# A change to a kernel

A Trainium2 kernel in raw Bass. Each change is traced through the code before it is run; then its result is given, and at the end why.

## The inputs

From the reference program:

~~~python
kernel_name = 'mk_decoder_postln_d1_seqx_r4_8337d4'
~~~

The reference program's inputs, by name, type and shape:

~~~text
x: float32 [16, 256, 256]
ctx_1024: float32 [16, 256, 256]
L0_attn_Wk: float32 [256, 256]
L0_attn_Wq: float32 [256, 256]
L0_attn_Wv: float32 [256, 256]
L0_attn_Wo: float32 [256, 256]
L0_attn_bo: float32 [256]
L0_attn_kln_g: float32 [16]
L0_attn_kln_b: float32 [16]
L0_attn_qln_g: float32 [16]
L0_attn_qln_b: float32 [16]
L0_xattn_Wq: float32 [256, 256]
L0_xattn_bq: float32 [256]
L0_xattn_Wk: float32 [256, 256]
L0_xattn_bk: float32 [256]
L0_xattn_Wv: float32 [256, 256]
L0_xattn_bv: float32 [256]
L0_xattn_Wo: float32 [256, 256]
L0_xattn_bo: float32 [256]
L0_ffn_router_w: float32 [8, 256]
L0_ffn_w1: float32 [8, 512, 256]
L0_ffn_b1: float32 [8, 512]
L0_ffn_w2: float32 [8, 256, 512]
L0_ffn_b2: float32 [8, 256]
~~~

## The kernel

This version passes the check below. Parts that the changes do not touch are left out, as marked.

~~~python
from contextlib import ExitStack
from itertools import count as counting
import numpy as np
import concourse.bass as bass
from concourse import mybir
F32 = mybir.dt.float32
BF16 = mybir.dt.bfloat16
I32 = mybir.dt.int32
ALU = mybir.AluOpType
ACT = mybir.ActivationFunctionType
AX = mybir.AxisListType
P = 128
B, T, E, H = 16, 256, 256, 16
D = E // H
NT = T // P
KC = E // P
N = B * T
NE, F, TOPK = 8, 512, 2
FC = F // P
EPS = 1e-5
GRP = 4
NG = H // GRP
PADDED = 32
STRIPS = P // PADDED
MASKED = -1e30
LOWEST = -3e38
MAGIC = 0x5F3759DF - 2 ** 31
REGION = N + P
PADS = NE * REGION
ROW = 272
COL_CW, COL_ID = E, E + NE
TILES = (TOPK * N - P) // P + NE
# ... lines 33 to 38 stand in the diff
SUM_AT, LAY_AT = 2, 3
SCORE_AT, MAXT_AT, EXP_AT, WEIGH_AT = 8, 12, 13, 14
OUT_AT, PROJECT_AT, MOMENTS_AT, ROOT_AT, LN_AT = 18, 19, 21, 23, 24
LOGITS_AT = 25
LATE = BLOCKS - 4
# ... lines 44 to 46 left out
ROUTED = NT * max(BATCHES.values())
# ... lines 48 to 56 left out
MEASURE_AT = {0: 45, 1: 49, 2: 53, 3: 57, 4: 61, 5: 65}
ROOTS_AT = {0: 49, 1: 53, 2: 57, 3: 61, 4: 65}
SCALE_ROWS_AT = {0: 54, 1: 58, 2: 62, 3: 66, 4: 69}
# ... lines 60 to 65 left out
def block_at(q, at):
    n, rest = divmod(q - at, 4)
    return n if rest == 0 and 0 <= n < BLOCKS else None
# ... lines 69 to 75 left out
def crossed(n):
    return n >= B
def ring_places():
    jobs = []
    def place(name, n, only=True):
        if n is not None and only:
            jobs.append((name, n))
    for q in range(QUARTERS):
        r = q % 4
        if r == 0:
            place("maxT", block_at(q, MAXT_AT))
        elif r == 2:
            place("o0", block_at(q, OUT_AT))
        elif r == 3:
            place("onT", block_at(q, PROJECT_AT))
        place("pv", group_at(q, WEIGH_AT))
        if r == 0:
            place("qk0", block_at(q, QK_AT))
            n = block_at(q, LN_AT)
            place("x2T", n, n is not None and crossed(n))
# ... lines 96 to 107 stand in the diff
            place("wo", block_at(q, PROJECT_AT))
            place("rank", routed_at(q, RANK_AT))
        if q == FRONT_TURNED:
            place("table", 0)
    place("table", 1)
    return {job: i for i, job in enumerate(jobs)}
RING = ring_places()
def decoder_block(nc, x, xT, ctxT, wqk_self, wv_self, wo_self, wq_x, wk_x, wv_x, wo_x, bo_self, bo_x,
                  gains, shifts, bq_x, bk_x, bv_x, rope, router, w1, b1, w2, b2, consts, tables, out):
    p_dram = nc.dram_tensor("p_dram", (TOPK * N + 2 * NE * P, E), F32, kind="Internal").ap()
    xs_dram = nc.dram_tensor("xs_dram", (PADS + NE * P, ROW), F32, kind="Internal").ap()
    with ExitStack() as ctx:
        def sb(name, shape, dt=F32):
            return ctx.enter_context(nc.sbuf_tensor(name, shape, dt))
        def sem(name):
            return ctx.enter_context(nc.semaphore(name))
        def sems(name, n):
            return [sem(f"{name}_{p}") for p in range(n)]
        def apart(eng):
            eng.sem_inc(passed, 1)
        ident = sb("ident", [P, P])
        identb = sb("identb", [P, P], BF16)
        strips = sb("strips", [P, STRIPS, P], BF16)
        trib = sb("trib", [P, P], BF16)
        onesb = sb("onesb", [P, P], BF16)
        small = sb("small", [P, 256])
        w_self = sb("w_self", [P, KC * 4 * E])
        w_qk = w_self[:, 0:KC * 2 * E].rearrange("p (c e) -> p c e", c=KC)
        w_v = w_self[:, KC * 2 * E:KC * 3 * E].rearrange("p (c e) -> p c e", c=KC)
        w_o = w_self[:, KC * 3 * E:KC * 4 * E].rearrange("p (c e) -> p c e", c=KC)
        wx_q = sb("wx_q", [P, KC, E])
        wx_k = sb("wx_k", [P, KC, E])
# ... lines 140 to 146 stand in the diff
        cs = sb("cs", [P, 2, NT, 2, D])
        rb = sb("rb", [P, NT, 2 * E])
        rw = sb("rw", [P, KC, NE])
        w2s = sb("w2s", [P, FC, NE, E])
        rows_all = sb("rows_all", [P, N // P, ROW])
# ... lines 152 to 155 left out
        pT = sb("pT", [P, 2, GRP, NT * T])
        vaug = sb("vaug", [P, 4, NT, H, PADDED])
        oT = sb("oT", [P, 2, NG, T])
        qkn = sb("qkn", [P, 2, NT, 2 * E])
        sq = sb("sq", [P, NT, 2 * E])
# ... lines 161 to 167 left out
        part = sb("part", [P, 2, 3, GRP, NG])
# ... lines 169 to 171 left out
        vv = sb("vv", [P, 4 + 64])
# ... lines 173 to 181 left out
        ohb = sb("ohb", [P, ROUTED + 1, NE], BF16)
# ... lines 183 to 190 left out
        zrow = sb("zrow", [P, ROW])
# ... lines 192 to 216 left out
        ye = sq[:].rearrange("p t e -> p (t e)")[:, 0:OUT_BUFFERS * E].rearrange("p (a e) -> p a e", a=OUT_BUFFERS)
# ... lines 218 to 221 left out
        hpre = qkn[:, 0]
        hact = qkn[:, 1]
        def halves(group):
# ... lines 225 to 227 left out
            elif group < 3:
                flat, first = vflat[:, 2 * NT * H * PADDED:], 2
            elif group < 7:
                flat, first = rows_all[:].rearrange("p t e -> p (t e)"), 3
# ... lines 232 to 235 left out
        cst = pflat[:, 0:3 * P].rearrange("p (a t) -> p a t", a=3)
        bqk = spare[:, 0:2 * E].rearrange("p (q e) -> p q e", q=2)
        turned_bias = spare[:, 512:512 + 2 * E].rearrange("p (q e) -> p q e", q=2)
        bv = spare[:, 1024:1024 + E]
        bvT = spare[:, 1280:1280 + E].rearrange("p (c t) -> p c t", c=KC)
        gb = pflat[:, 1536:1536 + 2 * NT * 2 * D].rearrange("p (a t q d) -> p a t q d", a=2, t=NT, q=2)
        gp = pflat[:, 1792:1792 + 4 * P].rearrange("p (j h d) -> p j h d", j=4, d=D)
        wm = pflat[:, 2816:2816 + 64]
        columns4 = pflat[:, 3072:3072 + 4 * P].rearrange("p (j t) -> p j t", j=STRIPS)
        PS = ctx.enter_context(nc.psum_tensor("PS", [P, 4096], F32))
        def bank(k):
            return PS[:, k * 512:(k + 1) * 512]
# ... lines 248 to 258 stand in the diff
        xin_in, xb_in = sems("xin_in", 2), sems("xb_in", 2)
        ring_filled = [sem("ring_filled_0"), sem("ring_filled_1")]
        ring_drained = [sem("ring_drained_0"), sem("ring_drained_1")]
        squared, head_var = sem("squared"), sem("head_var")
        chain_link, scaled = sem("chain_link"), sem("scaled")
        eps_ready, log_ready, seeded = sem("eps_ready"), sem("log_ready"), sem("seeded")
        rope_link, summed, roped = sem("rope_link"), sem("summed"), sem("roped")
        scores_pe, max_a, max_b = sem("scores_pe"), sem("max_a"), sem("max_b")
        combined, max_in = sem("combined"), sems("max_in", NG)
        scoresT_pe, exp_a, exp_b = sem("scoresT_pe"), sem("exp_a"), sem("exp_b")
        masked = sem("masked")
        rec_ready = sem("rec_ready")
        xb_ready, y_link = sem("xb_ready"), sem("y_link")
        shift_ready, row_ready = sem("shift_ready"), sem("row_ready")
        router_link, gap_ready, odds_ready = sem("router_link"), sem("gap_ready"), sem("odds_ready")
        hot_ready, cw_ready, rank_ready = sem("hot_ready"), sem("cw_ready"), sem("rank_ready")
        place_ready, place_link, prob_ready = sem("place_ready"), sem("place_link"), sem("prob_ready")
        scattered_front, scattered_rest = sem("scattered_front"), sem("scattered_rest")
        moe_in, biases_in = sem("moe_in"), sem("biases_in")
        table_link, table_ready = sem("table_link"), sem("table_ready")
        columns_ready, measured = sem("columns_ready"), sem("measured")
        pads_out = sem("pads_out")
        rows_in = sems("rows_in", ROW_BUFFERS)
        w1_in = sems("w1_in", W1_BUFFERS)
        xsT_pe, xsT_ready, h_pe, hpre_ready = sem("xsT_pe"), sem("xsT_ready"), sem("h_pe"), sem("hpre_ready")
        hact_ready, y_pe = sem("hact_ready"), sem("y_pe")
        biased, rowid_ready = sem("biased"), sem("rowid_ready")
        stored = sems("stored", OUT_BUFFERS)
# ... lines 287 to 293 stand in the diff
        pcol = small[:, 16:17]
        idcol = small[:, 17:18]
        jrow = small[:, 32:32 + N // P]
        tri8 = small[:, 128:192].rearrange("p (e f) -> p e f", e=NE)
# ... lines 298 to 302 left out
        def ring_slot(job):
            return bank(6 + RING[job] % 2)
# ... lines 305 to 313 left out
        def await_drained(eng, job):
            eng.wait_ge(drained_by(job), RING[job] // 2 + 1)
        def columns(normed, ended):
            lo = 2 if ended is not None else 4
            hi = 4 + 64 if normed is not None and not crossed(normed) else 4
            return (lo, hi) if hi > lo else None
        def tile_rows(n, t):
            return rows_all[:, (n % B) * NT + t, 0:E]
# ... lines 322 to 351 left out
        def _(sp):
            def load_xin(n):
                if n is None:
                    return
                if n >= 2:
                    await_filled(sp, ("v", n - 2))
                src = (ctxT if crossed(n) else xT).rearrange("(c p) n -> p c n", p=P)
                s = n % B
                sp.dma_start(xin[:, n % 2], src[:, :, s * T:(s + 1) * T]).then_inc(xin_in[n % 2], 16)
            def load_xb(n):
                if n is None or crossed(n):
                    return
                if n >= 2:
                    await_drained(sp, ("wo", n - 2))
                src = x.rearrange("(n p) e -> p n e", p=P)
                sp.dma_start(xb[:, n % 2], src[:, n * NT:(n + 1) * NT, :]).then_inc(xb_in[n % 2], 16)
            def lay_max(n):
                if n is None:
                    return
                await_drained(sp, ("maxT", n))
                for g in range(NG):
                    first = D if g < 2 else 0
                    sp.dma_start(qkT[first:P:PADDED, n % 3, 0, g], nmaxT[g:H:NG, :]).then_inc(max_in[g], 16)
            def lay_pads(n):
                first = 2 * (n - 2)
                if n == 2:
                    sp.wait_ge(zrow_ready, 1)
                for k in range(first, first + 2):
                    if not 0 <= k < PADS // (CHUNKS * P):
                        continue
                    dst = xs_dram[k * CHUNKS * P:(k + 1) * CHUNKS * P, :].rearrange("(a p) w -> p a w", p=P)
                    sp.dma_start(dst, zrow[:].unsqueeze(1).to_broadcast([P, CHUNKS, ROW])).then_inc(pads_out, 16)
                if n == 2:
                    dst = xs_dram[PADS:PADS + NE * P, :].rearrange("(a p) w -> p a w", p=P)
                    sp.dma_start(dst, zrow[:].unsqueeze(1).to_broadcast([P, NE, ROW])).then_inc(pads_out, 16)
            def load_first(j):
                if j >= TILES:
                    return
                e = expert_of(sp, j)
                if j == 2:
                    sp.wait_ge(scoresT_pe, NG * (BLOCKS - 2))
                if j >= W1_BUFFERS:
                    sp.wait_ge(h_pe, j - W1_BUFFERS + 1)
                sp.dma_start(w1_buffer(j), w1[:, :, bass.ds(e, 1), :].rearrange("p c o f -> p c (o f)")
                             ).then_inc(w1_in[j % W1_BUFFERS], 16)
            def load_rows(j):
                if j >= TILES:
                    return
                if j == FRONT:
                    sp.wait_ge(scattered_rest, 16 * TOPK * (N - FRONT_TOKENS) // P)
                await_table(sp, j)
                start = sp.value_load(table_of(j)[:, 1, j:j + 1], min_val=0, max_val=PADS + NE * P - P)
                if j >= ROW_BUFFERS:
# ... lines 405 to 414 stand in the diff
                             (wx_v[:], wv_x), (wx_o[:], wo_x), (bo[:, 1], bo_x), (bqk[:, 0], bq_x),
                             (bqk[:, 1], bk_x), (bv, bv_x), (cs[:], rope), (rw[:], router)):
                sp.dma_start(dst, src).then_inc(late_in, 16)
            for q in range(QUARTERS):
                lay_max(block_at(q, MAXT_AT))
                n = block_at(q, V_AT - 7)
                if n is not None and n >= 2:
                    load_xin(n)
# ... lines 423 to 426 left out
                if q == TILES_AT - 2:
                    await_filled(sp, ("pv", (BLOCKS - 3, NG - 1)))
                    sp.wait_ge(pads_out, PADS_DONE)
                    sp.wait_ge(scattered_front, 16 * TOPK * (FRONT_TOKENS // P))
# ... lines 431 to 434 left out
                if n == B + 3:
                    await_filled(sp, ("wo", B - 1))
                    sp.dma_start(b2s, b2).then_inc(biases_in, 16)
                if n == B - 2:
                    for c in range(FC):
                        src = b1[0:1, :, c * P:(c + 1) * P].rearrange("o e (p u) -> p e (o u)", u=1)
                        sp.dma_start(b1T[:, :, c:c + 1], src, allow_slow_non_contiguous=True
                                     ).then_inc(biases_in, 16)
            def fetch_group(group):
                if group == 0:
                    await_filled(sp, ("pv", (BLOCKS - 1, NG - 1)))
                for o in range(OUT_BUFFERS):
                    sp.wait_ge(stored[o], 16 * stored_by(DONE_BY[group], o))
                n, r0 = NORM_GROUPS[group], P * sum(NORM_GROUPS[:group])
                src = p_dram[0:TOPK * N, :].rearrange("(k n) e -> k n e", k=TOPK)[:, r0:r0 + n * P, :]
# ... lines 450 to 452 left out
            def send_group(group):
                n, r0 = NORM_GROUPS[group], P * sum(NORM_GROUPS[:group])
                sp.wait_ge(normed, group + 1)
# ... lines 456 to 472 left out
            sp.wait_ge(out_done, 16 * GROUPS)
        @block.tensor
        def _(pe):
            def score(u):
# ... lines 477 to 480 left out
                if g == 0:
                    await_drained(pe, ("qT", n))
                    await_drained(pe, ("kT", n))
# ... lines 484 to 491 left out
                if not cross:
                    if k == 0:
                        pe.wait_ge(mask_ready, 1)
# ... lines 495 to 539 left out
            def weigh(u):
# ... lines 541 to 545 left out
                if g == 0:
                    await_drained(pe, ("v", n))
# ... lines 548 to 589 left out
            def project_qk(n, t):
# ... lines 591 to 593 left out
                if t == 0:
# ... lines 595 to 597 left out
                    if crossed(n):
                        await_drained(pe, ("x1T", n))
# ... lines 600 to 611 left out
            def project_v(n):
# ... lines 613 to 615 left out
                if n == 0:
                    pe.wait_ge(mid_in, 16 * N_MID)
# ... lines 618 to 624 left out
            def turn_qk(name, n, qk):
                if n is None:
                    return
                job = (name, n)
                if crossed(n):
                    pe.wait_ge(roped, n - B + 1)
                else:
                    pe.wait_ge(scaled, n + 1)
                await_room(pe, job)
                for c in range(KC):
                    for t in range(NT):
                        e0 = qk * E + c * P
                        ins = pe.transpose(ring_slot(job)[:, c * T + t * P:c * T + (t + 1) * P],
                                           qkn[:, n % 2, t, e0:e0 + P], ident[:])
                ins.then_inc(filled_by(job), 1)
            def turn_o(n, t):
# ... lines 641 to 643 left out
                await_drained(pe, ("pv", (n, NG - 1)))
# ... lines 645 to 649 left out
            def turn_on(n):
# ... lines 651 to 653 left out
                await_drained(pe, ("o0", n))
                await_drained(pe, ("o1", n))
# ... lines 656 to 661 left out
            def project_o(n):
# ... lines 663 to 665 left out
                await_drained(pe, ("onT", n))
# ... lines 667 to 673 left out
            def rate(n):
                if n is None or not crossed(n):
                    return
                job = ("logits", n)
                await_drained(pe, ("x2T", n))
# ... lines 679 to 684 left out
            def count_tokens(n):
# ... lines 686 to 692 left out
                hot = ohb[:].rearrange("p j e -> p (j e)")
                pe.matmul(o[:, 0:(nt + 1) * NE], trib[:], hot[:, 0:(nt + 1) * NE], start=True, stop=False,
                          skip_group_check=True)
                for d in range(1, nt + 1):
                    ins = pe.matmul(o[:, d * NE:(nt + 1) * NE], onesb[:], hot[:, 0:(nt + 1 - d) * NE],
                                    start=False, stop=(d == nt), skip_group_check=True)
                ins.then_inc(filled_by(job), 1)
            def prepare_gains():
                pe.wait_ge(gp_ready, 1)
                for j in range(4):
                    ins = pe.transpose(bank(0)[:, j * P:(j + 1) * P], gp[:, j].rearrange("p h d -> p (h d)"),
                                       ident[:])
                ins.then_inc(gp_pe, 1)
# ... lines 706 to 717 stand in the diff
                job = ("table", which)
                pe.wait_ge(columns_ready, 3 * (which + 1))
                await_room(pe, job)
                for i in range(3):
                    ins = pe.transpose(ring_slot(job)[:, i * P:(i + 1) * P], wide[:, i, :], ident[:])
                ins.then_inc(filled_by(job), 1)
            def moe_bank(n, j):
                return bank(2 * n + j % 2)
            def turn_tile(j):
# ... lines 727 to 734 left out
                for c in range(KC):
                    ins = pe.transpose(moe_bank(0, j)[:, c * P:(c + 1) * P],
                                       rows[:, j % ROW_BUFFERS, c * P:(c + 1) * P], ident[:])
# ... lines 738 to 754 left out
            def second_layer(j):
# ... lines 756 to 761 left out
                if j >= 2:
                    pe.wait_ge(biased, j - 1)
                for c in range(FC):
                    w = w2s[:, c, bass.ds(e, 1), :].rearrange("p o f -> p (o f)")
# ... lines 766 to 776 stand in the diff
                if r == 0:
                    turn_max(block_at(q, MAXT_AT))
                elif r == 2:
                    turn_o(block_at(q, OUT_AT), 0)
                elif r == 3:
                    turn_on(block_at(q, PROJECT_AT))
                if q >= NG * BLOCKS + SCORE_AT:
# ... lines 784 to 788 left out
                first_layer(q - TILES_AT - 1)
                turn_tile(q - TILES_AT)
                if r == 0:
                    project_qk(block_at(q, QK_AT), 0)
# ... lines 793 to 813 stand in the diff
                second_layer(q - TILES_AT - 2)
            for j in range(EARLY, TILES + 2):
                first_layer(j - 1)
                turn_tile(j)
# ... lines 818 to 821 left out
        def _(act):
# ... lines 823 to 832 left out
            def drain_x1T(n):
                if n is None or not crossed(n):
# ... lines 835 to 837 left out
                if n > B:
                    await_filled(act, ("qk1", n - 1))
                act.activation(x1T[:].rearrange("p c t -> p (c t)"), ring_slot(job), ACT.Copy
                               ).then_inc(drained_by(job), 1)
            def drain_x2T(n):
                if n is None or not crossed(n):
# ... lines 844 to 859 left out
            def weights(u, half):
# ... lines 861 to 869 left out
                src = ST_HALF[half].rearrange("p (i c) -> p i c", i=2)[:, :, 0:wide]
# ... lines 871 to 882 left out
            def drain_qk(n, t):
# ... lines 884 to 887 left out
                if t == 0 and n >= 2:
                    await_filled(act, ("kT", n - 2))
                act.activation(qkn[:, n % 2, t, :], ring_slot(job), ACT.Copy).then_inc(drained_by(job), 1)
            def drain_v(n):
# ... lines 892 to 895 left out
                if n == 0:
                    act.wait_ge(pool_ready, N_POOL)
                if n >= 4:
                    await_filled(act, ("pv", (n - 4, NG - 1)))
                act.activation(vaug[:, n % 4, :, :, 0:D],
                               ring_slot(job).rearrange("p (t h d) -> p t h d", t=NT, d=D), ACT.Copy
                               ).then_inc(drained_by(job), 1)
            def drain_turned(name, n, qk):
                if n is None:
                    return
                job = (name, n)
                await_filled(act, job)
                if n >= 3:
                    act.wait_ge(scoresT_pe, NG * (n - 2))
                if n == 0:
                    act.wait_ge(gv_ready, 1)
                for b in range(2):
                    dst = qkT[:, n % 3, qk, 2 * b:2 * b + 2, :].rearrange("p g t -> p (g t)")
                    if crossed(n):
                        factor, term = within[:, b:b + 1], beyond[:, b:b + 1] if qk else none[:]
                    else:
# ... lines 917 to 924 stand in the diff
                if n >= 1:
                    act.wait_ge(head_var, n)
                act.activation(sq[:].rearrange("p t e -> p (t e)"), qkn[:, n % 2].rearrange("p t e -> p (t e)"),
                               ACT.Square, scale=float(D) ** -0.5).then_inc(squared, 1)
            n_seed = counting(1)
            def seed_roots(normed, ended):
# ... lines 931 to 936 left out
                if at[1] > 4:
                    act.wait_ge(head_var, normed + 1)
# ... lines 939 to 943 left out
                act.activation(chain[:, 0, c], vv[:, c], ACT.Ln, bias=eps[:, 0:1]).then_inc(log_ready, 1)
                act.wait_ge(log_ready, i)
                act.activation(chain[:, 1, c], chain[:, 0, c], ACT.Exp, scale=-0.5).then_inc(seeded, 1)
            def normalise(n):
# ... lines 948 to 950 left out
                for t in range(NT):
                    ins = act.activation(tile_rows(n, t), y[:, n % 2, t, :], ACT.Identity, bias=shift[:, t:t + 1],
                                         scale=chain[:, 1, 2 + t:3 + t])
# ... lines 954 to 960 left out
            def turn_out(j):
                if not 0 <= j < TILES:
                    return
                if j == 0:
                    await_filled(act, ("qk1", BLOCKS - 1))
# ... lines 966 to 968 left out
                act.activation(xsT[:, j % 2], bank(j % 2)[:, 0:E], ACT.Copy
# ... lines 970 to 977 left out
            for q in range(QUARTERS):
# ... lines 979 to 982 left out
                elif r == 2:
                    square(block_at(q, SQUARE_AT))
                elif r == 3:
                    seed_roots(block_at(q, CHAIN_AT), block_at(q, ROOT_AT))
                    drain_onT(block_at(q, PROJECT_AT))
                drain_pv(group_at(q, WEIGH_AT))
                weights(group_at(q, EXP_AT), 0)
                weights(group_at(q, EXP_AT), 1)
                if r == 0:
# ... lines 992 to 1007 stand in the diff
                                     scale=ls[:, group % 4, 1, i:i + 1])
                if i == NORM_GROUPS[group] - 1:
                    ins.then_inc(normed, 1)
            for j in range(EARLY - 1, TILES):
                turn_out(j + 1)
                gelu(j)
                place = group_step(j, SCALE_ROWS_AT, 2)
                if place is not None:
                    group, step = place
# ... lines 1017 to 1019 left out
            def seed_group(group):
# ... lines 1021 to 1023 left out
                act.activation(t0, moments[:, group % 4, 0:n, 1], ACT.Ln, bias=eps[:, 1:2]).then_inc(tail_log, 1)
                act.wait_ge(tail_log, i)
                act.activation(yy, t0, ACT.Exp, scale=-0.5).then_inc(tail_seeded, 1)
# ... lines 1027 to 1033 left out
            normalise_group(ENDING[0])
            seed_group(ENDING[2])
            normalise_group(ENDING[1])
            normalise_group(ENDING[2])
            seed_group(ENDING[3])
# ... lines 1039 to 1067 stand in the diff
            dve.wait_ge(mid_in, 16 * N_MID)
            for a in range(2):
# ... lines 1070 to 1075 stand in the diff
                dve.memset(begun[:, 0], 0.0)
                dve.tensor_scalar(tokid[:], jrow, float(P), pcol, ALU.mult, ALU.add
                                  ).then_inc(init_link, 1)
                dve.wait_ge(init_link, next(n_init))
                dve.tensor_scalar(zrow[:, COL_ID:COL_ID + NE], iota8, float(P), idcol, ALU.mult, ALU.add
                                  ).then_inc(init_link, 1)
# ... lines 1082 to 1103 stand in the diff
                    return
                n, g = u
                if half == 0:
                    dve.wait_ge(scores_pe, NG * n + g + 1)
                    if g == 0 and n >= 2:
                        await_filled(dve, ("maxT", n - 2))
                src = S_HALF[half].rearrange("p (i c) -> p i c", i=2)
                i0 = 2 * half
                if crossed(n):
                    dst = part[:, n % 2, 0:2, i0:i0 + 2, g].rearrange("p b i -> p i b")
                    src = src.rearrange("p i (b k) -> p i b k", b=2)
                else:
                    dst = part[:, n % 2, :, i0:i0 + 2, g].rearrange("p b i -> p i b")
                    src = src[:, :, 0:P + T].rearrange("p i (b k) -> p i b k", b=3)
                dve.tensor_reduce(dst, src, AX.X, ALU.max, negate=True).then_inc((max_a, max_b)[half], 1)
            def combine(n):
                if n is None or crossed(n):
# ... lines 1121 to 1126 left out
            def take_roots(normed, ended):
# ... lines 1128 to 1136 left out
                dve.scalar_tensor_tensor(out=t1, in0=vv[:, c], scalar=EPS, in1=t0, op0=ALU.add, op1=ALU.mult
# ... lines 1138 to 1142 left out
                if ended is not None:
                    if ended >= 1:
                        dve.wait_ge(row_ready, ended)
                    dve.scalar_tensor_tensor(out=shift[:], in0=vv[:, 0:2], scalar=-1.0, in1=chain[:, 1, 2:4],
                                             op0=ALU.mult, op1=ALU.mult).then_inc(shift_ready, 1)
            def scale_heads(n):
                if n is None or crossed(n):
                    return
                for t in range(NT):
# ... lines 1152 to 1159 stand in the diff
                                  ).then_inc(head_var, 1)
            def rotate(n, t):
                if n is None or not crossed(n):
                    return
                job = (("qk0", "qk1")[t], n)
                await_filled(dve, job)
                await_filled(dve, ("kT", n - 2))
                if n > B:
                    dve.wait_ge(summed, 2 * (n - 1 - B) + t + 1)
                else:
                    dve.wait_ge(head_var, B)
                src = ring_slot(job).rearrange("p (q h d) -> p q h d", q=2, d=D)
                a = qkn[:, n % 2, t].rearrange("p (q h d) -> p q h d", q=2, d=D)
                s = sq[:, t].rearrange("p (q h d) -> p q h d", q=2, d=D)
                h = D // 2
                def table(j, lo, hi):
                    return cs[:, j, t, :, lo:hi].unsqueeze(2).to_broadcast([P, 2, H, hi - lo])
                dve.tensor_tensor(a, src, table(0, 0, D), ALU.mult)
                dve.tensor_tensor(s[:, :, :, 0:h], src[:, :, :, h:D], table(1, 0, h), ALU.mult)
                dve.tensor_tensor(s[:, :, :, h:D], src[:, :, :, 0:h], table(1, h, D), ALU.mult
                                  ).then_inc(drained_by(job), 1)
            def sum_turn(n, t):
                if n is None or not crossed(n):
                    return
                await_drained(dve, (("qk0", "qk1")[t], n))
                dve.tensor_tensor(qkn[:, n % 2, t], qkn[:, n % 2, t], sq[:, t], ALU.add).then_inc(summed, 1)
            def lay_out(n):
                if n is None or not crossed(n):
# ... lines 1188 to 1194 left out
            def divide(n, t):
# ... lines 1196 to 1200 left out
                dve.reciprocal(rec[:, t, :], m[:, :, D]).then_inc(rec_ready, 1)
# ... lines 1202 to 1204 left out
                dve.tensor_tensor(on[:, t, :].rearrange("p (i b d) -> p b i d", b=2, d=D),
                                  m[:, :, 0:D].rearrange("p (b i) d -> p b i d", b=2),
                                  bc(rec[:, t, :].rearrange("p (b i) -> p b i", b=2), D), ALU.mult).then_inc(drained_by(job), 1)
# ... lines 1208 to 1217 left out
            def moments_of(n):
                if n is None:
                    return
                await_drained(dve, ("wo", n))
# ... lines 1222 to 1224 left out
                for t in range(NT):
                    dve.bn_aggr(vv[:, t:t + 3:2], bst[:, t, :]).then_inc(y_link, 1)
                    dve.wait_ge(y_link, next(n_y))
            def take_logits(n):
# ... lines 1229 to 1237 left out
                await_drained(dve, job)
            def best(src, k, nt):
                rev_t = rev[:].unsqueeze(1).to_broadcast([P, nt, NE])
                hit = sel[:, 0:nt, 0, :]
                dve.tensor_reduce(top[:, k, 0:nt], src, AX.X, ALU.max).then_inc(router_link, 1)
                dve.wait_ge(router_link, next(n_route))
                dve.tensor_tensor(hit, src, bc(top[:, k, 0:nt], NE), ALU.is_ge).then_inc(router_link, 1)
# ... lines 1245 to 1247 left out
                dve.tensor_reduce(first[:, k, 0:nt], hit, AX.X, ALU.max).then_inc(router_link, 1)
# ... lines 1249 to 1285 left out
            def take_ranks(n):
# ... lines 1287 to 1298 left out
                await_drained(dve, job)
# ... lines 1300 to 1345 left out
            def widen_columns(which):
                if which == 1:
                    await_drained(dve, ("table", 0))
# ... lines 1349 to 1358 left out
            def take_table(which):
# ... lines 1360 to 1366 left out
                await_drained(dve, job)
                dve.sem_inc(table_ready, 1)
            def add_first_bias(j):
# ... lines 1370 to 1372 left out
                if j == 0:
                    dve.wait_ge(biases_in, 16 * (FC + 1))
                    await_filled(dve, ("kT", BLOCKS - 1))
# ... lines 1376 to 1403 left out
            for q in range(QUARTERS):
# ... lines 1405 to 1407 left out
                if r == 0:
                    take_ranks(routed_at(q, PLACE_AT))
                    maxima(group_at(q, SCORE_AT), 0)
                    maxima(group_at(q, SCORE_AT), 1)
# ... lines 1412 to 1414 left out
                elif r == 1:
                    maxima(group_at(q, SCORE_AT), 0)
                    maxima(group_at(q, SCORE_AT), 1)
# ... lines 1418 to 1421 left out
                elif r == 2:
                    maxima(group_at(q, SCORE_AT), 0)
                    divide(block_at(q, OUT_AT), 0)
                    maxima(group_at(q, SCORE_AT), 1)
# ... lines 1426 to 1431 left out
                else:
                    maxima(group_at(q, SCORE_AT), 0)
                    maxima(group_at(q, SCORE_AT), 1)
                    combine(block_at(q, MAXT_AT - 1))
                    take_roots(block_at(q, CHAIN_AT), block_at(q, ROOT_AT))
                    lay_out(block_at(q, LAY_AT))
# ... lines 1438 to 1447 stand in the diff
                elif q == FRONT_COUNTED:
                    count_front()
                elif q == FRONT_ORDERED:
                    order_tiles(1)
# ... lines 1452 to 1496 left out
            def add_halves_at(j):
                place = group_step(j, MEASURE_AT)
                if place is not None:
                    add_halves(*place)
            def measure_at(j):
                place = group_step(j, MEASURE_AT)
                if place is not None:
                    measure_rows(*place)
                place = group_step(j, ROOTS_AT)
# ... lines 1506 to 1553 left out
        def _(pool):
            pool.memset(vaug[:], 1.0).then_inc(pool_ready, 1)
            def prepare_rope(step):
# ... lines 1557 to 1563 left out
                if step == 0:
                    pool.wait_ge(late_in, 16 * N_LATE)
# ... lines 1566 to 1579 left out
            def add_bias(n):
                if n is None:
                    return
                if crossed(n):
                    s = n - B
                    pool.wait_ge(row_ready, s + 1)
                    await_drained(pool, ("wo", n - 2))
                    src = rows_all[:, s * NT:(s + 1) * NT, 0:E]
                    if n == B:
                        pool.wait_ge(bo_ready, 1)
                else:
                    pool.wait_ge(xb_in[n % 2], 16 * (n // 2 + 1))
                    src = xb[:, n % 2]
# ... lines 1593 to 1640 left out
            def scatter(q):
                for last in BATCHES:
# ... lines 1643 to 1652 left out
                    u = group_at(q + 1, SCORE_AT)
                    if u is not None:
                        pool.wait_ge(scores_pe, NG * u[0] + u[1] + 1)
                    for c in range(2 * j, ends):
                        apart(pool)
                        pool.indirect_dma_start(
                            out=xs_dram,
                            out_offset=bass.IndirectOffsetOnAxis(ap=posi[:, batch_index(last), c:c + 1], axis=0),
                            in_=rows_all[:, t0 + c // TOPK, :], in_offset=None
# ... lines 1662 to 1671 left out
            for q in range(QUARTERS):
# ... lines 1673 to 1675 left out
                mask(group_at(q, EXP_AT), 0)
                mask(group_at(q, EXP_AT), 1)
                combine_weights(routed_at(q, RANK_AT))
                find_places(routed_at(q, PLACE_AT))
# ... lines 1680 to 1686 stand in the diff
                store_tile(j)
def shape_constants():
    ident = np.eye(P, dtype=np.float32)
    later = np.triu(np.ones((P, P), np.float32), 1)
    cst = np.stack([ident, later * np.float32(MASKED), later], axis=1)
    small = np.zeros((P, 256), np.float32)
    small[:, 0:8] = np.arange(NE)
    small[:, 8:16] = np.arange(NE) * REGION
    small[:, 16] = np.arange(P)
    small[:, 17] = np.arange(P) + N
    small[:, 32:32 + TILES] = np.arange(TILES)
    small[:, 128:192] = np.tril(np.ones((NE, NE), np.float32)).reshape(-1)
    inv = (1.0 / np.float32(10000.0) ** (np.arange(0, D, 2, dtype=np.float32) / np.float32(D))).astype(np.float32)
    ang = np.arange(T, dtype=np.float32)[:, None] * inv
    ang = np.concatenate([ang, ang], 1)
    sign = np.concatenate([-np.ones(D // 2), np.ones(D // 2)]).astype(np.float32)
    rope = np.stack([np.cos(ang), np.sin(ang) * sign]).astype(np.float32)
    rope = rope.reshape(2, NT, P, 1, D).transpose(2, 0, 1, 3, 4)
    rope = np.concatenate([rope * np.float32(D ** -0.5), rope], axis=3)
    return cst, small, np.ascontiguousarray(rope)
def kernel(**inputs):
# ... lines 1708 to 1714 left out
    def qk(q, k):
        return np.broadcast_to(np.stack([q, k]), (P, NT, 2, D))
    cst, small, rope = shape_constants()
# ... lines 1718 to 1752 left out
~~~

## The check

Each version is built for the chip and then run in the instruction-level simulator with its race detector on. The run must end, and the outputs must be finite and agree with the reference within bounds. A version can fail by a data race, a semaphore race, a deadlock, NaN or inf, wrong values, a read of memory that it has not written, or a refusal by the build. The simulator fills memory that was never written with NaN and refuses most reads of bytes that still belong to an earlier tile.

## Change 1, to the kernel above

~~~diff
--- before.py
+++ after.py
@@ -33,6 +33,7 @@
 ROW_BUFFERS, OUT_BUFFERS, W1_BUFFERS = 7, 3, 4
 ROWS_AHEAD, W1_AHEAD = 4, 2
 CHUNKS = 11
+WARM = 32
 BLOCKS = 2 * B
 QK_AT, V_AT, SQUARE_AT, VAR_AT, CHAIN_AT, SCALE_AT = 0, 2, 2, 2, 3, 4
 TURN_X1, TURN_Q, TURN_K = -1, 5, 6
@@ -96,12 +97,14 @@
         elif r == 1:
             n = block_at(q, LOGITS_AT)
             place("logits", n, n is not None and crossed(n))
+            place("qT", block_at(q, TURN_Q), q < SCORE_AT)
             place("qk1", block_at(q, QK_AT + 1))
-            place("qT", block_at(q, TURN_Q))
+            place("qT", block_at(q, TURN_Q), q >= SCORE_AT)
         elif r == 2:
             place("o1", block_at(q, OUT_AT))
+            place("kT", block_at(q, TURN_K), q < SCORE_AT)
             place("v", block_at(q, V_AT))
-            place("kT", block_at(q, TURN_K))
+            place("kT", block_at(q, TURN_K), q >= SCORE_AT)
         else:
             n = block_at(q, TURN_X1)
             place("x1T", n, n is not None and crossed(n))
@@ -140,7 +143,6 @@
         wx_v = sb("wx_v", [P, KC, E])
         wx_o = sb("wx_o", [P, KC, E])
         bo = sb("bo", [P, 2, E])
-        gv = sb("gv", [P, 4])
         gvb = sb("gvb", [P, 2, 2, 2])
         within, beyond, none = sb("within", [P, 2]), sb("beyond", [P, 2]), sb("none", [P, 1])
         eps = sb("eps", [P, 2])
@@ -248,11 +250,12 @@
         S_BANK, ST_BANK = (2, 3, 0, 1), (2, 3, 4, 5)
         S_HALF, ST_HALF = (PS[:, 1024:2048], PS[:, 0:1024]), (PS[:, 1024:2048], PS[:, 2048:3072])
         passed = sem("passed")
-        early_in, mid_in, late_in = sem("early_in"), sem("mid_in"), sem("late_in")
+        weights_in, early_in, mid_in, late_in = sem("weights_in"), sem("early_in"), sem("mid_in"), sem("late_in")
+        warm_ready, square_link = sem("warm_ready"), sem("square_link")
         ident_ready, centered = sem("ident_ready"), sem("centered")
         mask_laid, mask_pe, mask_ready = sem("mask_laid"), sem("mask_pe"), sem("mask_ready")
         init_link, pool_ready, zrow_ready = sem("init_link"), sem("pool_ready"), sem("zrow_ready")
-        gp_ready, gp_pe, gv_taken, gv_ready = sem("gp_ready"), sem("gp_pe"), sem("gv_taken"), sem("gv_ready")
+        gp_ready, gp_pe, gv_ready = sem("gp_ready"), sem("gp_pe"), sem("gv_ready")
         rope_ready = sem("rope_ready")
         bvT_pe, bvT_ready = sem("bvT_pe"), sem("bvT_ready")
         vbias_pe, bo_ready, bias_link = sem("vbias_pe"), sem("bo_ready"), sem("bias_link")
@@ -287,7 +290,7 @@
         halves_in, added = sems("halves_in", GROUPS), sem("added")
         moments_ready, tail_log, tail_seeded = sem("moments_ready"), sem("tail_log"), sem("tail_seeded")
         norm_link, norm_ready, normed, out_done = sem("norm_link"), sem("norm_ready"), sem("normed"), sem("out_done")
-        N_EARLY, N_MID, N_LATE, N_POOL = 2, 4, 12, 1
+        N_EARLY, N_MID, N_LATE, N_POOL = 1, 4, 12, 1
         PADS_DONE = 16 * (PADS // (CHUNKS * P) + 1)
         iota8 = small[:, 0:8]
         iota8_region = small[:, 8:16]
@@ -405,10 +408,10 @@
                     sp.wait_ge(rowid_ready, j - ROW_BUFFERS + 1)
                 sp.dma_start(rows[:, j % ROW_BUFFERS, :], xs_dram[bass.ds(start, P), :]
                              ).then_inc(rows_in[j % ROW_BUFFERS], 16)
+            sp.dma_start(w_qk, wqk_self).then_inc(weights_in, 16)
+            load_xin(0)
             sp.dma_start(cst, consts).then_inc(early_in, 16)
-            sp.dma_start(w_qk, wqk_self).then_inc(early_in, 16)
-            load_xin(0)
-            for dst, src in ((small[:], tables), (w_v, wv_self), (gb[:, 0], gains), (gb[:, 1], shifts)):
+            for dst, src in ((gb[:, 0], gains), (gb[:, 1], shifts), (small[:], tables), (w_v, wv_self)):
                 sp.dma_start(dst, src).then_inc(mid_in, 16)
             load_xin(1)
             for dst, src in ((w_o, wo_self), (bo[:, 0], bo_self), (wx_q[:], wq_x), (wx_k[:], wk_x),
@@ -706,12 +709,12 @@
             def turn_bias():
                 pe.wait_ge(late_in, 16 * N_LATE)
                 for c in range(KC):
-                    ins = pe.transpose(bank(1)[:, c * P:(c + 1) * P], bv[:, c * P:(c + 1) * P], ident[:])
+                    ins = pe.transpose(bank(4)[:, c * P:(c + 1) * P], bv[:, c * P:(c + 1) * P], ident[:])
                 ins.then_inc(bvT_pe, 1)
             def fold_bias():
                 pe.wait_ge(bvT_ready, 1)
                 for c in range(KC):
-                    ins = pe.matmul(bank(4)[:, 0:E], bvT[:, c, :], wx_o[:, c, :], start=(c == 0),
+                    ins = pe.matmul(bank(5)[:, 0:E], bvT[:, c, :], wx_o[:, c, :], start=(c == 0),
                                     stop=(c == KC - 1))
                 ins.then_inc(vbias_pe, 1)
             def turn_table(which):
@@ -766,11 +769,15 @@
                     ins = pe.matmul(moe_bank(2, j)[:, 0:E], hact[:, j % 2, c * P:(c + 1) * P], w,
                                     start=(c == 0), stop=(c == FC - 1))
                 ins.then_inc(y_pe, 1)
-            pe.wait_ge(ident_ready, 1)
-            pe.wait_ge(mask_laid, 1)
-            for j in range(STRIPS):
-                ins = pe.transpose(bank(5)[:, j * P:(j + 1) * P], columns4[:, j, :], ident[:])
-            ins.then_inc(mask_pe, 1)
+            def lay_strips():
+                pe.wait_ge(ident_ready, 1)
+                pe.wait_ge(mask_laid, 1)
+                for j in range(STRIPS):
+                    ins = pe.transpose(bank(5)[:, j * P:(j + 1) * P], columns4[:, j, :], ident[:])
+                ins.then_inc(mask_pe, 1)
+            pe.wait_ge(warm_ready, 1)
+            for j in range(WARM):
+                pe.matmul(bank(4)[:, 0:P], onesb[:], onesb[:], start=True, stop=True)
             for q in range(QUARTERS):
                 r = q % 4
                 score(group_at(q, SCORE_AT))
@@ -793,21 +800,28 @@
                     turn_x2(block_at(q, LN_AT))
                 elif r == 1:
                     rate(block_at(q, LOGITS_AT))
+                    if q < SCORE_AT:
+                        turn_qk("qT", block_at(q, TURN_Q), 0)
                     project_qk(block_at(q, QK_AT + 1), 1)
-                    turn_qk("qT", block_at(q, TURN_Q), 0)
+                    if q >= SCORE_AT:
+                        turn_qk("qT", block_at(q, TURN_Q), 0)
                 elif r == 2:
                     turn_o(block_at(q, OUT_AT), 1)
+                    if q < SCORE_AT:
+                        turn_qk("kT", block_at(q, TURN_K), 1)
                     project_v(block_at(q, V_AT))
-                    turn_qk("kT", block_at(q, TURN_K), 1)
+                    if q >= SCORE_AT:
+                        turn_qk("kT", block_at(q, TURN_K), 1)
                 else:
                     turn_x1(block_at(q, TURN_X1))
                     project_o(block_at(q, PROJECT_AT))
                     count_tokens(routed_at(q, RANK_AT))
-                if q == 0:
+                if q == 1:
+                    lay_strips()
                     prepare_gains()
-                elif q == 6:
+                elif q == 9:
                     turn_bias()
-                elif q == 7:
+                elif q == 11:
                     fold_bias()
                 elif q == FRONT_TURNED:
                     turn_table(0)
@@ -917,8 +931,21 @@
                         factor, term = gvb[:, 0, b, qk:qk + 1], gvb[:, 1, b, qk:qk + 1]
                     ins = act.activation(dst, ring_slot(job), ACT.Identity, bias=term, scale=factor)
                 ins.then_inc(drained_by(job), 1)
+            def square_first(t):
+                await_drained(act, (("qk0", "qk1")[t], 0))
+                act.activation(sq[:, t], qkn[:, 0, t], ACT.Square, scale=float(D) ** -0.5).then_inc(squared, 1)
+            def prepare():
+                pe_gains = bank(0).rearrange("p (j t) -> p j t", j=4)[:, :, 0]
+                act.wait_ge(gp_pe, 1)
+                for b in range(2):
+                    keep = within[:, b:b + 1]
+                    act.activation(gvb[:, 0, b], pe_gains[:, 0:2], ACT.Identity, bias=none[:], scale=keep)
+                    act.activation(gvb[:, 1, b, 0:1], pe_gains[:, 2:3], ACT.Identity, bias=none[:], scale=keep)
+                    ins = act.activation(gvb[:, 1, b, 1:2], pe_gains[:, 3:4], ACT.Identity,
+                                         bias=beyond[:, b:b + 1], scale=keep)
+                ins.then_inc(gv_ready, 1)
             def square(n):
-                if n is None or crossed(n):
+                if n is None or crossed(n) or n < 2:
                     return
                 await_drained(act, ("qk0", n))
                 await_drained(act, ("qk1", n))
@@ -992,16 +1019,26 @@
                     drain_qk(block_at(q, QK_AT), 0)
                     drain_x2T(block_at(q, LN_AT))
                 elif r == 1:
+                    if q < SCORE_AT:
+                        drain_turned("qT", block_at(q, TURN_Q), 0)
                     drain_qk(block_at(q, QK_AT + 1), 1)
-                    drain_turned("qT", block_at(q, TURN_Q), 0)
+                    if q >= SCORE_AT:
+                        drain_turned("qT", block_at(q, TURN_Q), 0)
                 elif r == 2:
+                    if q < SCORE_AT:
+                        drain_turned("kT", block_at(q, TURN_K), 1)
                     drain_v(block_at(q, V_AT))
-                    drain_turned("kT", block_at(q, TURN_K), 1)
+                    if q >= SCORE_AT:
+                        drain_turned("kT", block_at(q, TURN_K), 1)
                 else:
                     drain_x1T(block_at(q, TURN_X1))
                     exp_gap(routed_at(q, RANK_AT))
                 turn_out(q - TILES_AT)
                 gelu(q - TILES_AT - 1)
+                if q < 2:
+                    square_first(q)
+                elif q == 3:
+                    prepare()
             def normalise_rows(group, i):
                 d = halves(group)
                 ins = act.activation(d[:, 1, i], d[:, 0, i], ACT.Identity, bias=ls[:, group % 4, 4, i:i + 1],
@@ -1039,29 +1076,24 @@
             normalise_group(ENDING[3])
         @block.vector
         def _(dve):
-            dve.wait_ge(early_in, 16 * N_EARLY)
-            dve.tensor_copy(ident[:], cst[:, 0, :]).then_inc(ident_ready, 1)
+            dve.memset(onesb[:], 1.0).then_inc(warm_ready, 1)
             n_init = counting(1)
-            for i in range(GRP):
-                ins = dve.tensor_copy(columns4[:, :, PADDED * i:PADDED * (i + 1)],
-                                      cst[:, 1, :].rearrange("p (j m) -> p j m", j=STRIPS))
-            ins.then_inc(mask_laid, 1)
+            dve.wait_ge(weights_in, 16)
             heads = w_qk.rearrange("p c (h d) -> p (c h) d", d=D)
             dve.tensor_reduce(wm, heads, AX.X, ALU.add).then_inc(init_link, 1)
             dve.wait_ge(init_link, next(n_init))
             dve.scalar_tensor_tensor(out=heads, in0=bc(wm, D), scalar=-1.0 / D, in1=heads, op0=ALU.mult,
                                      op1=ALU.add).then_inc(centered, 1)
-            dve.tensor_copy(identb[:], cst[:, 0, :])
-            dve.tensor_copy(trib[:], cst[:, 2, :])
-            dve.memset(onesb[:], 1.0)
-            dve.wait_ge(mask_pe, 1)
-            dve.tensor_copy(strips[:].rearrange("p j q -> p (j q)"), bank(5)).then_inc(mask_ready, 1)
-            dve.memset(ohb[:], 0.0)
-            dve.memset(rows_all[:, :, COL_CW:], 0.0)
-            dve.memset(zrow[:], 0.0)
+            dve.wait_ge(early_in, 16 * N_EARLY)
+            dve.tensor_copy(ident[:], cst[:, 0, :]).then_inc(ident_ready, 1)
+            for i in range(GRP):
+                ins = dve.tensor_copy(columns4[:, :, PADDED * i:PADDED * (i + 1)],
+                                      cst[:, 1, :].rearrange("p (j m) -> p j m", j=STRIPS))
+            ins.then_inc(mask_laid, 1)
             dve.memset(none[:], 0.0)
             dve.memset(eps[:, 0:1], EPS).then_inc(eps_ready, 1)
             dve.memset(eps[:, 1:2], 4 * EPS).then_inc(eps_ready, 1)
+            dve.wait_ge(ident_ready, 1)
             dve.tensor_reduce(within[:], ident[:].rearrange("p (i b d) -> p b i d", i=GRP, b=2), AX.XY, ALU.add)
             for b in range(2):
                 dve.tensor_reduce(beyond[:, b:b + 1], ident[:, D * (1 - b):P:PADDED], AX.X, ALU.add)
@@ -1070,6 +1102,15 @@
                 src = gb[:, a, 0].unsqueeze(2).to_broadcast([P, 2, P // D, D])
                 ins = dve.tensor_scalar(gp[:, 2 * a:2 * a + 2], src, float(E) ** -0.25, None, ALU.mult)
             ins.then_inc(gp_ready, 1)
+            def take_strips():
+                dve.tensor_copy(identb[:], cst[:, 0, :])
+                dve.wait_ge(mask_pe, 1)
+                dve.tensor_copy(strips[:].rearrange("p j q -> p (j q)"), bank(5)).then_inc(mask_ready, 1)
+            def prepare_routing():
+                dve.tensor_copy(trib[:], cst[:, 2, :])
+                dve.memset(ohb[:], 0.0)
+                dve.memset(rows_all[:, :, COL_CW:], 0.0)
+                dve.memset(zrow[:], 0.0)
             def prepare_tables():
                 dve.tensor_scalar(rev[:], iota8, -1.0, float(NE), ALU.mult, ALU.add)
                 dve.tensor_copy(carries[:, 0], iota8_region)
@@ -1082,22 +1123,12 @@
                 dve.wait_ge(init_link, next(n_init))
                 dve.tensor_scalar(zrow[:, COL_ID:COL_ID + NE], zrow[:, COL_ID:COL_ID + NE], float(N), None, ALU.add
                                   ).then_inc(zrow_ready, 1)
-            def prepare():
-                dve.wait_ge(gp_pe, 1)
-                dve.tensor_copy(gv[:], bank(0).rearrange("p (j t) -> p j t", j=4)[:, :, 0]).then_inc(gv_taken, 1)
-                dve.wait_ge(gv_taken, 1)
-                for b in range(2):
-                    dve.tensor_scalar(gvb[:, 0, b], gv[:, 0:2], within[:, b:b + 1], None, ALU.mult)
-                    dve.tensor_scalar(gvb[:, 1, b, 0:1], gv[:, 2:3], within[:, b:b + 1], None, ALU.mult)
-                    ins = dve.tensor_scalar(gvb[:, 1, b, 1:2], gv[:, 3:4], within[:, b:b + 1], beyond[:, b:b + 1],
-                                            ALU.mult, ALU.add)
-                ins.then_inc(gv_ready, 1)
             def take_bias():
                 dve.wait_ge(bvT_pe, 1)
-                dve.tensor_copy(bvT.rearrange("p c t -> p (c t)"), bank(1)[:, 0:E]).then_inc(bvT_ready, 1)
+                dve.tensor_copy(bvT.rearrange("p c t -> p (c t)"), bank(4)[:, 0:E]).then_inc(bvT_ready, 1)
             def add_folded():
                 dve.wait_ge(vbias_pe, 1)
-                dve.tensor_tensor(bo[:, 1], bank(4)[:, 0:E], bo[:, 1], ALU.add).then_inc(bo_ready, 1)
+                dve.tensor_tensor(bo[:, 1], bank(5)[:, 0:E], bo[:, 1], ALU.add).then_inc(bo_ready, 1)
             n_chain, n_rope, n_y, n_rec, n_route = (counting(1) for _ in range(5))
             def maxima(u, half):
                 if u is None:
@@ -1152,8 +1183,21 @@
                     heads = qkn[:, n % 2, t].rearrange("p (h d) -> p h d", d=D)
                     ins = dve.tensor_tensor(heads, heads, bc(chain[:, 1, 4 + 32 * t:36 + 32 * t], D), ALU.mult)
                 ins.then_inc(scaled, 1)
+            def square_second(t):
+                await_drained(dve, (("qk0", "qk1")[t], 1))
+                dve.scalar_tensor_tensor(out=sq[:, t], in0=qkn[:, 1, t], scalar=1.0 / D, in1=qkn[:, 1, t],
+                                         op0=ALU.mult, op1=ALU.mult).then_inc(square_link, 1)
+            def early_variances(n, t):
+                if n == 0:
+                    dve.wait_ge(squared, t + 1)
+                else:
+                    dve.wait_ge(square_link, t + 1)
+                ins = dve.tensor_reduce(vv[:, 4 + 32 * t:36 + 32 * t], sq[:, t].rearrange("p (h d) -> p h d", d=D),
+                                        AX.X, ALU.add)
+                if t == 1:
+                    ins.then_inc(head_var, 1)
             def variances(n):
-                if n is None or crossed(n):
+                if n is None or crossed(n) or n < 2:
                     return
                 dve.wait_ge(squared, n + 1)
                 dve.tensor_reduce(vv[:, 4:], sq[:].rearrange("p t (h d) -> p (t h) d", d=D), AX.X, ALU.add
@@ -1438,10 +1482,21 @@
                     residual(block_at(q, PROJECT_AT))
                     weigh_choices(routed_at(q, RANK_AT))
                 if q == 0:
-                    prepare()
-                elif q == 6:
+                    early_variances(0, 0)
+                elif q == 1:
+                    take_strips()
+                elif q == 2:
+                    early_variances(0, 1)
+                elif q == 4:
+                    prepare_routing()
+                    square_second(0)
+                    early_variances(1, 0)
+                elif q == 5:
+                    square_second(1)
+                    early_variances(1, 1)
+                elif q == 10:
                     take_bias()
-                elif q == 8:
+                elif q == 12:
                     add_folded()
                 elif q == 9:
                     prepare_tables()
@@ -1680,7 +1735,7 @@
                 scatter(q)
                 if 0 <= q - 16 < 4 * NT:
                     prepare_rope(q - 16)
-                if q == 12:
+                if q == 14:
                     pool.dma_start(w2s[:], w2).then_inc(moe_in, 16)
                 store_tile(q - TILES_AT - 3)
             for j in range(EARLY - 3, TILES):
~~~

### Trace

1. Diff, in order.
- `WARM = 32`.
- Ring order: for q < 8, qT goes before qk1 and kT before v.
- `gv` and `gv_taken` are dropped. `weights_in`, `warm_ready` and `square_link` are added. `N_EARLY` becomes 1.
- SP: w_qk and xin load first, then cst; the mid loads are reordered.
- PE: turn_bias moves to bank 4 at q=9 and fold_bias to bank 5 at q=11. The strips move to q=1 (bank 5), and there are 32 warm matmuls in bank 4.
- ACT: `square_first` at q=0,1 and `prepare` at q=3 (bank 0 to gvb). `square` skips n<2.
- DVE: the preamble is reordered. `take_strips` is at q=1, `prepare_routing` at q=4, the early variances at q=0,2,4,5, take_bias at q=10 and add_folded at q=12.
- Pool: the w2s load moves from q=12 to q=14.

2. Ring order against PE order. With TURN_Q=5 and TURN_K=6, q<8 admits only qT of block 0 (q=5) and kT of block 0 (q=6). `ring_places` puts qT(0) then qk1(1) at q=5, and kT(0) then v(1) at q=6. PE calls `turn_qk("qT", ...)` before `project_qk(..., 1)`, and kT before `project_v`. ACT drains in that same order. At q=9, n=1, the old order holds in all three places. The slots agree.

3. Does the new order deadlock? PE at q=5 waits `scaled` >= 1, which DVE's scale_heads(0) supplies at SCALE_AT=4.
- scale_heads(0) needs take_roots(0) at q=3, hence ACT's seed at q=3, which waits `head_var` >= 1.
- `head_var` comes from DVE q=2, which waits `squared` >= 2, given by ACT at q=0 and q=1 after its own drains.
- ACT's drain of qT(0) waits `gv_ready`, incremented by ACT itself at q=3 after `gp_pe`. PE gives that at q=1, from `gp_ready` in DVE's preamble.
- DVE q=1 waits `mask_pe`, given by PE q=1 after `ident_ready` and `mask_laid`, both in DVE's preamble.
- DVE q=4 waits the drain of qk0(1), and q=5 that of qk1(1). Neither needs a later DVE step.

There is no cycle.

4. Counts. `squared` is 2 after block 0 and block 1 adds none. Block 2 makes 3, and `variances(2)` waits n+1 = 3. The last self block, n=15, waits 16 and the total is 2+14 = 16. `head_var` gets one increment per block, because only t==1 increments. `square(2)` at q=10 waits 2, and `rotate` at n=B waits 16, both exact. `init_link` keeps its sequence, since the mean subtraction still takes value 1.

5. Is sq rewritten too early? ACT writes sq[:,0] and sq[:,1] for block 0, and DVE reads them at q=0 and q=2. `square_second(0)` writes sq[:,0] at q=4 on DVE with no explicit wait on its own reads. In between, take_roots(0) at q=3 uses the seeds. ACT makes those after `act.wait_ge(head_var, normed + 1)`, so both reductions have completed. DVE's wait on `seeded` itself is left out, but the Ln/Exp seeds are its operands. sq[:,1] at q=5 has the same ordering.

6. Is vv rewritten while in use? `early_variances(1, 0)` writes vv[:,4:36] at q=4. ACT's Ln read of block 0 precedes `seeded`. DVE's own read in `t1 = (vv+EPS)*t0` feeds the chain that scale_heads(0) consumes. Block 1's second half goes to vv[:,36:68]. The old pattern `p (t h) d` also put 32 columns per t, so the layout is equal. The value is also equal: (x/16)*x against Square(x/4).

7. qkn. `square_second` waits the drains before reading ACT's data, and its result is guarded by `square_link` t+1 before the reduction. scale_heads(0) overwrites qkn[:,0] only after `squared` >= 2 was met on DVE. `square_first` awaits ACT's own drain.

8. `prepare` on ACT. `pe_gains` is [P,4] at stride 128 in bank 0, and each output is [P,2] or [P,1]; ScalarE may read PSUM, and `[P,1]` scale and bias operands are legal. within, beyond and none precede `gp_ready` on DVE, and ACT reaches them through PE's `gp_pe`. Do scores overwrite bank 0? They start at q=8 after `await_drained(pe, ("qT", n))`, which follows `prepare` on ACT. The removed `gv_taken` guarded only gv, which no longer exists.

9. Preamble moves. `onesb` is written before `warm_ready`, which PE waits. PE's first ident use is lay_strips at q=1, after `ident_ready`. DVE's reduce of ident has the added `dve.wait_ge(ident_ready, 1)`. identb and strips are written before `mask_ready`, which score waits. PE's wait on `centered` stands in an omitted line. trib, copied at q=4, reads cst in pT; the first pT write is at EXP_AT=13 and depends on later DVE maxima. zrow's memset at q=4 precedes prepare_tables at q=9 and `zrow_ready`.

10. Banks 4 and 5 are the sharp place. The Trainium skill's PSUM page says two engines on one bank and quadrant at once raise a collision.
- Bank 4 takes the warm matmuls, which nobody reads, then turn_bias at q=9, read by DVE at q=10.
- Bank 5 takes the strips at q=1, read by DVE at q=1. fold_bias at q=11 waits `bvT_ready` from DVE q=10, later than that read. DVE reads it at the end of q=12.
- The next writer is the transposed scores, with `ST_BANK = (2, 3, 4, 5)`, whose exp is at q=13. Could PE write bank 5 before add_folded finishes? At q=13 the score of group 5 fills banks 2 and 3 first. ST half 0 reuses 2 and 3, so it needs `max_a` for that group, and DVE gives it at q=13, after add_folded in its queue. Banks 4 and 5 come after that on in-order PE matmuls. The exact wait is in lines left out, but sharing banks 2 and 3 calls for it.

11. Remainder. bv and bvT stay live until q=11 in `spare`, whose base is left out. bqk in that same view is loaded with the late set that prepare_rope waits for at q=16, so the view outlives q=11. w2s at q=14 still increments `moe_in`. Two net semaphores are added and gv's bytes are freed.

12. Forecast: no fault is met. The riskiest access is add_folded's read of bank 5 at q=12 against the transposed scores. It is closed by the q=13 `maxima(group_at(q, SCORE_AT), 0)`, which follows it on DVE and gates reuse of banks 2 and 3. The residual doubt is the omitted wait lines.

Verdict before the run: it passes the check (chance of passing: 85 in 100).

### Result

The version passed the check. It also gave the right result on a Trainium2 chip.

## Why change 1 passed

A near version failed with a data race:

~~~text
RaceCondition: Single-core race (core 0)
READ(ident) without proper synchronization with prior op WRITE(ident) which is DVE instruction #4, but this READ is only synchronized with DVE instructions through #2.
Prior Instruction I-16449 : DVE TensorCopy wait:S[early_in]>=16 out=[dt.float32@ident_set:[[128, 128], [1, 128]]] in=[dt.float32@pT_set:[[4096, 128], [1, 128]]]  update:S[ident_ready]++1
Current Instruction I-16457 : DVE TensorReduce out=[dt.float32@within_set:[[2, 128], [1, 2]]] in=[dt.float32@ident_set:[[128, 128], [16, 2], [32, 4], [1, 16]]] op=AluOpType.add axis=AxisListType.XY 
~~~

From that version to this one:

~~~diff
--- before.py
+++ after.py
@@ -1094,4 +1094,5 @@
             dve.memset(eps[:, 0:1], EPS).then_inc(eps_ready, 1)
             dve.memset(eps[:, 1:2], 4 * EPS).then_inc(eps_ready, 1)
+            dve.wait_ge(ident_ready, 1)
             dve.tensor_reduce(within[:], ident[:].rearrange("p (i b d) -> p b i d", i=GRP, b=2), AX.XY, ALU.add)
             for b in range(2):
~~~

The easiest place to break was the reordered vector preamble. `ident` is now copied after the weights are centred, and `within` and `beyond` are reduced from it on the same engine. The line that keeps this right is `dve.wait_ge(ident_ready, 1)`.

The near version lacks only that line. Its message names the TensorCopy into `ident` as DVE instruction #4, and the TensorReduce into `within` as synchronized only through #2. In the new order the memset of `onesb` is #1, the reduction into `wm` is #2, the centring is #3 and the copy is #4. The last wait before the reduction on one of the engine's own instructions is the one on `init_link`, which covers #2; the later wait on `early_in` is on a DMA.

The rule comes from the message, and the Trainium skill's VectorE page agrees: program order on that engine does not make a read after a write safe. The page also says one intervening instruction removed the measured staleness. Several stand here, so harm to a chip from the near version is unclear; not run.

Before the change, `ident` was copied first. The `init_link` wait on a later instruction, and then `dve.wait_ge(mask_pe, 1)`, whose increment PE makes after its own `ident_ready` wait, both stood before the reductions. The change moves the copy behind the first and moves the second into `take_strips`.

The trace in hindsight. Step 9 decided it: it quotes the added `dve.wait_ge(ident_ready, 1)` and ties it to the reduction of `ident`. The last step nevertheless ranked `add_folded`'s read of bank 5 as riskier, while the near version broke at `ident`.

Step 10 rested on left-out wait lines of the transposed scores, step 5 partly on the unseen wait on `seeded`, and step 11 on the unseen base of `spare`. The pass shows no race or wrong value at those places in the simulated run, and the chip run gave the right result; neither shows which unseen line orders them.

To carry over. When a preamble on VectorE is reordered, list for each moved write the waits that used to stand between it and its same-engine readers, and check that a wait covering that write still precedes each read.
